# A change to a kernel

A Trainium2 kernel in raw Bass. Each change is traced through the code before it is run; then its result is given, and at the end why.

## The inputs

From the reference program:

~~~python
kernel_name = 'mk_adaln_ffn_d2_seqx_r2_a3fd0e'
~~~

The reference program's inputs, by name, type and shape:

~~~text
x: float32 [32, 128, 2048]
itok_B_3_7: int32 [32]
itok_B_0_7: int32 [32]
itok_B_2182_4065: int32 [32]
_lenS: int32 [32]
L0_cond_A: float32 [8, 2048, 16]
L0_cond_B: float32 [8, 16, 2048]
L0_ffn_up: float32 [16, 128, 512]
L0_ffn_down: float32 [16, 512, 128]
L0_ffn_perm: int32 [2048]
L1_cond_W_sess: float32 [8, 128, 256]
L1_cond_b_sess: float32 [8, 256]
L1_cond_W2: float32 [256, 128]
L1_cond_b2: float32 [128]
L1_ffn_qweight: int32 [2048, 1536]
L1_ffn_weight_scale: float32 [2048, 1]
L1_ffn_weight_zero_point: float32 [2048, 1]
L1_ffn_bias: float32 [2048]
~~~

## The kernel

This version passes the check below. Parts that the changes do not touch are left out, as marked.

~~~python
from contextlib import ExitStack
import numpy as np
import concourse.bass as bass
from concourse import mybir
F32 = mybir.dt.float32
F32R = mybir.dt.float32r
BF16 = mybir.dt.bfloat16
F16 = mybir.dt.float16
I32 = mybir.dt.int32
ALU = mybir.AluOpType
ACT = mybir.ActivationFunctionType
P = 128
B, C, D = 32, 128, 2048
NA, R = 8, 16
H, M = 16, 512
NS, HID = 8, 256
NK = D // P
GB = 4
GT = GB * C
NG = B // GB
HQ = 4
NQ = H // HQ
MT = M // P
KG = 7 * R
NIT = NQ * NG
STEPS = NIT * HQ
UNROLL = 8
LAST = STEPS // UNROLL
AHEAD = 2
KC = NK // HQ
CREDIT = 1
def earlier(i, k, lag):
    i2, k2 = i + (k - lag) // UNROLL, (k - lag) % UNROLL
    if isinstance(i, int) and not 0 <= i2 < LAST:
        return None
    return i2, k2
def step_loop(engine, body, tail):
    for k in range(UNROLL):
        body(0, k, k // HQ + AHEAD)
    with engine.Fori(1, (NG - AHEAD) // 2) as i:
        for k in range(UNROLL):
            body(i, k, 2 * i + (k // HQ + AHEAD))
    with engine.Fori((NG - AHEAD) // 2, LAST) as i:
        for k in range(UNROLL):
            body(i, k, None)
    for k in range(tail):
        body(LAST, k, None)
def wait(engine, sem, count):
    if not (isinstance(count, int) and count <= 0):
        engine.wait_ge(sem, count)
def build(nc, xT, adown, bdown, up, down, w_sess, b_sess, w2, b2, qw, dense, perm, perm_row,
          adapter, session, chan_len, time_len, ident, expand, rows, out):
    with ExitStack() as top:
        def sem(name):
            return top.enter_context(nc.semaphore(name))
        def sb(ctx, name, shape, dt):
            return ctx.enter_context(nc.sbuf_tensor(name, shape, dt))
        g_dram = nc.dram_tensor("g_parts", [H, 3, R, NA, M], BF16).ap()
        bx_dram = nc.dram_tensor("bx_parts", [NG, P, GT], BF16).ap()
        ws_dram = nc.dram_tensor("ws_parts", [NS * C + 1, 2 * HID], F32).ap()
        y_dram = nc.dram_tensor("y_rows", [NIT, P, HQ, GT], F32).ap()
        x1_dram = nc.dram_tensor("x1_rows", [NG * D, GT], F32).ap()
        ident_sb = sb(top, "ident_sb", [P, P], F32)
        rows_sb = sb(top, "rows_sb", [P, 2], F32)
        perm_sb = sb(top, "perm_sb", [P, NK], I32)
        shift = sb(top, "shift", [P, NK], I32)
        ysum = sb(top, "ysum", [P, STEPS], F32)
        dense_sb = sb(top, "dense_sb", [P, 3, NK], F32)
# ... lines 69 to 76 left out
        b2_sb = sb(st01, "b2_sb", [P, 1], F32)
        w2h = sb(st01, "w2h", [P, 2, P], F32R)
        w2l = sb(st01, "w2l", [P, 2, P], F32R)
        dwt = sb(st01, "dwt", [P, HQ, 2, MT, P], F32R)
        gw = sb(st01, "gw", [P, HQ, NA, M], BF16)
        bxw = sb(st01, "bxw", [P, 2, GT], BF16)
        xt = sb(st01, "xt", [P, 2, HQ, GT], F32)
        psum = top.enter_context(nc.psum_tensor("psum", [P, 8, 512], F32))
        s_small = sem("small_loaded")
        s_tab = sem("tables_ready")
        s_up = sem("up_loaded")
        s_bld = sem("b_loaded")
        s_apg = sem("a_rows_loaded")
        s_acol = sem("a_tiles_picked")
        s_xc = [sem(f"x_chunk_loaded{c}") for c in range(2)]
        s_xcu = sem("x_chunk_used")
        s_draw = sem("down_loaded")
        s_dpart = sem("down_part_made")
        s_gmm = sem("g_product")
        s_ghi = sem("g_high")
        s_gsp = sem("g_split")
        s_gst = sem("g_stored")
        s_bxa = sem("bx_chunk_added")
        s_bxe = sem("bx_copied")
        s_sel = sem("select_ready")
        s_bxs = sem("bx_selected")
        s_bsp = sem("bx_split")
        s_bst = sem("bx_stored")
        s_bst1 = sem("later_bx_stored")
        s_wsp = sem("w_split")
        s_wst = sem("w_stored")
        s_dhi = sem("down_high")
        s_dv = sem("vector_step")
        s_bmid = sem("bx_middle")
        s_tot = sem("y_totals")
        s_ph1 = sem("stage0_done")
        st0 = ExitStack()
        up_sb = sb(st0, "up_sb", [P, 2, M], F32)
        arow = sb(st0, "arow", [P, NK, P], F32)
        acol = sb(st0, "acol", [P, 2, P], F32)
        zrow = sb(st0, "zrow", [1, 2 * HID], F32)
        gpart = sb(st0, "gpart", [P, 3, 2, M], BF16)
        grest = sb(st0, "grest", [P, 2, M], F32)
        cmask = sb(st0, "cmask", [P, B], F32)
        w_row = sb(st0, "w_row", [P, 2, B], F32)
        wraw = sb(st0, "wraw", [P, NS, HID], F32)
        wsp = sb(st0, "wsp", [P, NS, 2, HID], F32R)
        draw0 = sb(st0, "draw0", [P, HQ, MT * P], F32)
        w2raw = sb(st0, "w2raw", [P, 2, P], F32)
        ad_i = sb(st0, "ad_i", [P, B], I32)
        se_i = sb(st0, "se_i", [P, B], I32)
        cl_i = sb(st0, "cl_i", [P, B], I32)
        tl_i = sb(st0, "tl_i", [P, B], I32)
        pr_i = sb(st0, "pr_i", [P, D], I32)
        bs_sb = sb(st0, "bs_sb", [P, 2, NS], F32)
# ... lines 132 to 154 left out
        expand_sb = sb(stb, "expand_sb", [P, P], F32)
# ... lines 156 to 162 left out
        U = [psum[:, 0:2, :], psum[:, 2:4, :]]
        DN, TX, YP, TY = (psum[:, b, :] for b in range(4, 8))
# ... lines 165 to 167 left out
        s_dld = sem("down_parts_ready")
# ... lines 169 to 174 left out
        s_gl = sem("gelu_done")
        s_gs = sem("gelu_split")
# ... lines 177 to 218 left out
        s_acc = sem("dense_product")
        s_t = sem("zero_point_applied")
        s_du = sem("scale_applied")
        s_o = sem("out_ready")
        s_os = [sem(f"out_stored{n}") for n in range(8)]
        block = top.enter_context(nc.Block())
        SMALL = 16 * 14
        def wait_y_used(eng, g, half, k):
            hh = 2 * g + half
            if k >= 4:
                wait(eng, s_yu, hh * (NK - 1) + k - 3)
            elif not (isinstance(hh, int) and hh == 0):
                if k < 3:
                    eng.wait_ge(s_yu, (hh - 1) * (NK - 1) + k + NK - 3)
                else:
                    eng.wait_ge(s_acc, hh * 8)
        def enter_stage1(eng):
            eng.wait_ge(s_ph1, 4)
        @block.sync
        def _(sp):
            for dst, src in ((perm_sb, perm), (ad_i, adapter), (se_i, session), (cl_i, chan_len),
                             (tl_i, time_len), (rows_sb, rows), (ident_sb, ident),
                             (expand_sb, expand), (pr_i, perm_row), (b2_sb, b2)):
                sp.dma_start(dst[:], src[:]).then_inc(s_small, 16)
            sp.dma_start(bs_sb[:].rearrange("p a b -> p (a b)"), b_sess[:]).then_inc(s_small, 16)
            sp.dma_start(dense_sb[:].rearrange("p a b -> p (a b)"), dense[:]).then_inc(s_small, 16)
            sp.dma_start(w2raw[:].rearrange("p a b -> p (a b)"), w2[:]).then_inc(s_small, 16)
            sp.dma_start(wraw[:], w_sess[:].rearrange("(s c) h -> c s h", c=C)).then_inc(s_small, 16)
            sp.dma_start(bcol[:], bdown.rearrange("(k p) r -> p k r", p=P)).then_inc(s_bld, 16)
            def load_chunk(g, c):
                for h in range(2):
                    row = g * D + (c * KC + h * (KC // 2)) * P
                    row = row if isinstance(row, int) else sp.snap(row)
                    wait(sp, s_xcu, 2 * (HQ * g + c) + h - 1)
                    sp.dma_start(xch[:, h, :, :],
                                 xT[bass.ds(row, KC // 2 * P), :].rearrange("(k p) t -> p k t", p=P)).then_inc(s_xc[h], 16)
            def load_up(g):
                g = g if isinstance(g, int) else sp.snap(g)
                wait(sp, s_gmm, g)
                sp.dma_start(up_sb[:].rearrange("p h m -> p (h m)"),
                             up[:, bass.ds(g * 2 * M, 2 * M)]).then_inc(s_up, 16)
            def load_down(q, dst):
                sp.dma_start(dst[:].rearrange("p a m -> p (a m)"),
                             down[:, q * HQ * MT * P:(q + 1) * HQ * MT * P]).then_inc(s_draw, 16)
            load_up(0)
            load_chunk(0, 0)
            load_down(0, draw0)
            for c in range(1, HQ):
                load_chunk(0, c)
            load_up(1)
            for c in range(HQ):
                load_chunk(1, c)
            with sp.Fori(2, H // 2) as g:
                load_up(g)
            def load_bx(g, par, free, stored):
                g = g if isinstance(g, int) else sp.snap(g)
                if not (isinstance(stored, int) and stored == 0):
                    wait(sp, s_bst1, stored)
                    sp.sem_inc(s_sp_seen, 1)
                wait(sp, s_u, free)
                sp.dma_start(bxw[:, par, :],
                             bx_dram[bass.ds(g, 1), :, :].rearrange("o p m -> (o p) m")).then_inc(s_bld1[par], 16)
            for q in range(NQ):
                for hq in range(HQ):
                    h = q * HQ + hq
                    wait(sp, s_u, 2 * (STEPS // NQ * q - HQ + 1 + hq) if q else 0)
                    if h % 2 == 0:
                        sp.wait_ge(s_gst, 48 * (h // 2 + 1))
                    for rep in range(4):
                        parts, lo, n = ((0, 2), 2 * R * rep, 2 * R) if rep < 3 else ((2, 3), 6 * R, R)
                        sp.dma_start(gw[lo:lo + n, hq, :, :].rearrange("p a m -> p (a m)"),
                                     g_dram[h, parts[0]:parts[1], :, :, :].rearrange("x r a m -> (x r) (a m)")).then_inc(s_gld[hq], 16)
                def iteration(j, par):
                    it = NG * q + 2 * j + par
                    ahead = q == 0 and not (isinstance(j, int) and j == NG // 2 - 1)
                    if ahead:
                        for c in range(2):
                            load_chunk(it + AHEAD, c)
                    if not (isinstance(j, int) and it == NIT - 1):
                        last = isinstance(j, int) and j == NG // 2 - 1 and par == 1
                        load_bx((2 * j + par + 1) % NG, 1 - par, 2 * HQ * it, 0 if q or last else 64 * it)
                    if ahead:
                        for c in range(2, HQ):
                            load_chunk(it + AHEAD, c)
                if q == 0:
                    sp.wait_ge(s_bst, 64 * AHEAD)
                    load_bx(0, 0, 0, 0)
                iteration(0, 0)
                iteration(0, 1)
                with sp.Fori(1, NG // 2 - 1) as j:
                    iteration(j, 0)
                    iteration(j, 1)
                if q + 1 < NQ:
                    if q == 0:
                        sp.wait_ge(s_bst1, 64 * (NG - AHEAD))
                    else:
                        sp.wait_ge(s_dld, HQ * (q + 1))
                    load_down(q + 1, draw)
                iteration(NG // 2 - 1, 0)
                iteration(NG // 2 - 1, 1)
            sp.wait_ge(s_ph2, 4)
            def load_half(g, half):
                for k in range(NK):
                    n = k % 4
                    it = g + NG * (k // HQ)
                    it = it if isinstance(it, int) else sp.snap(it)
                    wait(sp, s_ysp, (2 * g + half) * NK + k - 3)
                    sp.dma_start(yr[:, n, :],
                                 y_dram[bass.ds(it, 1), :, k % HQ, :].rearrange("o p t -> (o p) t")).then_inc(s_yld[n], 16)
                    if 6 <= k < 14 and not (isinstance(g, int) and g == 0 and half == 0):
                        load_x1(g, half, k - 6)
            def load_x1(g, half, n):
                row = g * D + (half - 1) * 8 * P + n * P
                row = row if isinstance(row, int) else sp.snap(row)
                if n == 0 and isinstance(g, int):
                    sp.wait_ge(s_qf, NK)
                wait(sp, s_o, (2 * g + half - 1) * 8 + n - 3)
                sp.dma_start(x1r[:, n % 4, :], x1_dram[bass.ds(row, P), :]).then_inc(s_x1l[n % 4], 16)
            load_half(0, 0)
            load_half(0, 1)
# ... lines 339 to 341 left out
            for n in range(8):
                load_x1(NG, 0, n)
            for n in range(8):
                sp.wait_ge(s_os[n], 16 * NG * 2)
        @block.gpsimd
        def _(pool):
            pool.wait_ge(s_small, SMALL)
            for k in range(NK):
                nc.gpsimd.indirect_dma_start(
                    arow[:, k, :], None, adown[:],
                    bass.IndirectOffsetOnAxis(ap=perm_sb[:, k:k + 1], axis=0)).then_inc(s_apg, 16)
            pool.wait_ge(s_apg, 16 * NK)
            pool.wait_ge(s_tab, 1)
            def gather_x(it, par, n):
                nc.gpsimd.tensor_copy(sx_idx[:, par, :], x_idx[:, bass.ds(it, 1), :].rearrange("p o h -> p (o h)")).then_inc(s_idx, 1)
                pool.wait_ge(s_idx, n)
                pool.sem_inc(s_seen, 1)
                for hq in range(HQ):
                    nc.gpsimd.indirect_dma_start(
                        xt[:, par, hq, :], None, xT[:],
                        bass.IndirectOffsetOnAxis(ap=sx_idx[:, par, hq:hq + 1], axis=0)).then_inc(s_xld[par], 16)
            def gather_w(it, par, n):
                nc.gpsimd.tensor_copy(sw_idx[:, par, :], w_idx[:, bass.ds(it, 1), :].rearrange("p o h -> p (o h)")).then_inc(s_idx, 1)
                pool.wait_ge(s_idx, n)
                pool.sem_inc(s_seen, 1)
                for b in range(GB):
                    nc.gpsimd.indirect_dma_start(
                        ws[:, par, b, :, :].rearrange("p x h -> p (x h)").bitcast(F32), None, ws_dram[:],
                        bass.IndirectOffsetOnAxis(ap=sw_idx[:, par, b:b + 1], axis=0)).then_inc(s_wld[par], 16)
            def scatter_x1(it, par, hq):
                pool.wait_ge(s_x1, HQ * it + hq + 1)
                pool.sem_inc(s_seen, 1)
                nc.gpsimd.indirect_dma_start(
                    x1_dram[:], bass.IndirectOffsetOnAxis(ap=sx_idx[:, par, hq:hq + 1], axis=0),
                    xt[:, par, hq, :], None).then_inc(s_x1st[par], 16)
# ... lines 377 to 382 left out
            def down_parts(q, hq):
                pool.wait_ge(s_draw, 16 * (q + 1))
                nc.gpsimd.tensor_copy(dwt[:, hq, 0, :, :].rearrange("p m d -> p (m d)"), draw[:, hq, :]).then_inc(s_dpart, 1)
                pool.wait_ge(s_dpart, (q - 1) * HQ + hq + 1)
                nc.gpsimd.tensor_tensor(dwt[:, hq, 1, :, :].rearrange("p m d -> p (m d)"), draw[:, hq, :],
                                        dwt[:, hq, 0, :, :].rearrange("p m d -> p (m d)").bitcast(F32),
                                        ALU.subtract).then_inc(s_dld, 1)
# ... lines 390 to 403 left out
            def store_bx(g):
                pool.wait_ge(s_bsp, g + 1)
                pool.sem_inc(s_seen, 1)
                for lo, part in ((0, 0), (32, 1), (64, 2), (96, 0)):
                    pool.dma_start(bx_dram[bass.ds(g, 1), lo:lo + 32, :].rearrange("o p t -> (o p) t"),
                                   bxp[lo:lo + 32, part, :]).then_inc(s_bst1, 16)
            for q in range(NQ):
                def pair(j):
                    for par in range(2):
                        it = NG * q + 2 * j + par
                        iteration(it, par, q if isinstance(j, int) and j == NG // 2 - 1 and par == 1 else None)
                        if q == 0 and not (isinstance(j, int) and j == NG // 2 - 1):
                            store_bx(it + AHEAD)
# ... lines 417 to 424 left out
            for k in range(NK):
                wait(pool, s_qf, k - 1)
                nc.gpsimd.indirect_dma_start(
                    qraw[:, k % 2, :], None, qw[:],
                    bass.IndirectOffsetOnAxis(ap=perm_sb[:, k:k + 1], axis=0)).then_inc(s_q[k % 2], 16)
            with pool.Fori(0, 2 * NG) as hh:
                for n in range(8):
                    row = pool.snap(hh * 8 * P + n * P)
                    pool.wait_ge(s_o, hh * 8 + n + 1)
                    pool.sem_inc(s_seen, 1)
                    pool.dma_start(out[bass.ds(row, P), :], dt_[:, n, :]).then_inc(s_os[n], 16)
        @block.tensor
        def _(pe):
            pe.wait_ge(s_bld, 16)
            def weights(g):
                pe.wait_ge(s_up, 16 * g + 16)
                pe.wait_ge(s_acol, g + 1)
                wait(pe, s_gsp, g)
                for n in range(2):
                    mm = nc.tensor.matmul(psum[:, n, :], acol[:, n, :], up_sb[:, n, :], start=True, stop=True)
                mm.then_inc(s_gmm, 1)
            def bx_chunk(g, c):
                n = HQ * g + c
                wait(pe, s_bxa, n)
                for k in range(KC):
                    h = k // (KC // 2)
                    if k % (KC // 2) == 0:
                        pe.wait_ge(s_xc[h], 16 * (n + 1))
                    mm = nc.tensor.matmul(TY, bcol[:, c * KC + k, :], xch[:, h, k % (KC // 2), :],
                                          start=(k == 0), stop=(k == KC - 1))
                    if k % (KC // 2) == KC // 2 - 1:
                        mm.then_inc(s_xcu, 1)
            def bx_select(g):
                pe.wait_ge(s_bxa, HQ * (g + 1))
                pe.wait_ge(s_sel, g + 1)
                for b in range(GB):
                    mm = nc.tensor.matmul(YP[:, b * C:(b + 1) * C], sel[:, b, :],
                                          bx_sb[:, b * C:(b + 1) * C], start=True, stop=True)
                mm.then_inc(s_bxs, 1)
            for g in range(AHEAD):
                weights(g)
                for c in range(HQ):
                    bx_chunk(g, c)
                bx_select(g)
                pe.wait_ge(s_bxe, g + 1)
            with pe.Fori(AHEAD, H // 2) as g:
                weights(g)
            pe.wait_ge(s_gsp, H // 2)
            pe.sem_inc(s_ph1, 1)
            enter_stage1(pe)
            adapters = ad_v[0:1, :, :].rearrange("p i b -> p (i b)")
            chosen = [None] * GB
            def hidden(i, k, part):
                u = U[(k + part) % 2]
                for m in range(2):
                    for b in range(GB):
                        col = (2 * part + m) * P
                        g_tile = gw[0:KG, k % HQ, bass.ds(chosen[b], 1), col:col + P].rearrange("p o m -> p (o m)")
                        mm = nc.tensor.matmul(u[:, m, b * C:(b + 1) * C], g_tile,
                                              bxw[0:KG, k // HQ, b * C:(b + 1) * C], start=True, stop=True)
                mm.then_inc(s_u, 1)
            def step(i, k, group):
                s = UNROLL * i + k
                now, dn, tx = earlier(i, k, 0), earlier(i, k, 1), earlier(i, k, 2)
                m1, m2, ty = earlier(i, k, 6), earlier(i, k, 7), earlier(i, k, 8)
                if now:
# ... lines 491 to 495 left out
                    if k < HQ:
                        pe.wait_ge(s_gld[k], 64 * (i // (NG // 2) + 1))
                    wait(pe, s_gl, 2 * s)
                    hidden(i, k, 0)
                if tx:
# ... lines 501 to 578 left out
            for b in range(B):
                pe.wait_ge(s_sd, b + 2)
                bank = b // GB
                mm = nc.tensor.matmul(psum[:, bank, b % GB * C:(b % GB + 1) * C], ones[:], sdiag[:, b % 2, :],
                                      start=True, stop=True)
                mm.then_inc(s_sm, 1)
            def dense_group(g):
                for half in range(2):
                    for k in range(NK):
                        pe.wait_ge(s_qf, k + 1)
                        pe.wait_ge(s_ysp, g * 2 * NK + half * NK + k + 1)
                        for n in range(8):
                            if k == 0:
                                if half == 0 and isinstance(g, int):
                                    pe.wait_ge(s_se, n + 1)
                                else:
                                    pe.wait_ge(s_t, g * NK + half * 8 + n - 7)
                            col = (half * 8 + n) * P
                            nc.tensor.matmul(psum[:, n, :], q_sb[:, k, col:col + P], yh[:, k % 4, :],
                                             start=(k == 0), stop=False)
                            mm = nc.tensor.matmul(psum[:, n, :], q_sb[:, k, col:col + P], yl[:, k % 4, :],
                                                  start=False, stop=(k == NK - 1))
                            if k == NK - 1:
                                mm.then_inc(s_acc, 1)
                            elif n == 7:
                                mm.then_inc(s_yu, 1)
            dense_group(0)
            with pe.Fori(1, NG) as g:
                dense_group(g)
        @block.scalar
        def _(act):
            act.wait_ge(s_wsp, 1)
            act.dma_start(ws_dram[0:NS * C, :].rearrange("(s c) h -> c s h", c=C),
                          wsp[:].rearrange("p s x h -> p s (x h)").bitcast(F32)).then_inc(s_wst, 16)
            act.dma_start(ws_dram[NS * C:NS * C + 1, :], zrow[:]).then_inc(s_wst, 16)
            def prepare(g):
                act.wait_ge(s_gmm, g + 1)
                wait(act, s_gst, 48 * g)
                nc.scalar.activation(gpart[:, 0, :, :], psum[:, 0:2, :], ACT.Copy).then_inc(s_ghi, 1)
                act.wait_ge(s_gsp, g + 1)
                for part in range(3):
                    act.dma_start(g_dram[bass.ds(2 * g, 2), part, :, :, :].rearrange("h r a m -> (r a) h m"),
                                  gpart[:, part, :, :]).then_inc(s_gst, 16)
            def bx_copy(g):
                act.wait_ge(s_bxs, g + 1)
                nc.scalar.activation(bx_sb[:], YP, ACT.Copy).then_inc(s_bxe, 1)
            for g in range(AHEAD):
                prepare(g)
                if g == 0:
                    act.wait_ge(s_draw, 16)
                    nc.scalar.activation(dwt[:, :, 0, :, :].rearrange("p h m d -> p h (m d)"), draw0[:],
                                         ACT.Copy).then_inc(s_dhi, 1)
                bx_copy(g)
                act.wait_ge(s_bsp, g + 1)
                for lo, part in ((0, 0), (32, 1), (64, 2), (96, 0)):
                    act.dma_start(bx_dram[g, lo:lo + 32, :], bxp[lo:lo + 32, part, :]).then_inc(s_bst, 16)
            with act.Fori(AHEAD, H // 2) as g:
                prepare(g)
            act.wait_ge(s_wst, 32)
            act.wait_ge(s_gst, 48 * (H // 2))
            act.sem_inc(s_ph1, 1)
            enter_stage1(act)
            def gelu(i, k, part):
                s = UNROLL * i + k
                wait(act, s_dn, s - 1)
                nc.scalar.activation(ah[:, k % 2, part, :, :], U[(k + part) % 2], ACT.Gelu)
                wait(act, s_gs, 2 * s - 1 + part)
                nc.scalar.activation(raw[:, part, :, :], U[(k + part) % 2], ACT.Gelu).then_inc(s_gl, 1)
            def step(i, k, group):
                s = UNROLL * i + k
# ... lines 649 to 653 left out
                if tx:
# ... lines 655 to 658 left out
                    dst = xch_[:, tx[1] // HQ, :, tx[1] % HQ * P:(tx[1] % HQ + 1) * P]
                    nc.scalar.activation(dst, TX.rearrange("p (b t) -> p b t", b=GB), ACT.Copy).then_inc(s_xh, 1)
                if now:
                    act.wait_ge(s_u, 2 * s + 2)
                    gelu(i, k, 1)
                if ty:
                    v = UNROLL * ty[0] + ty[1]
                    act.wait_ge(s_ty, v + 1)
                    wait(act, s_yst, 16 * v + CREDIT)
                    nc.scalar.activation(yt[:].rearrange("p a b -> p (a b)"), TY, ACT.Copy).then_inc(s_ye, 1)
                if group is not None and k % HQ == HQ - 1:
                    bx_copy(group)
# ... lines 671 to 697 left out
            def unpack(k):
                act.wait_ge(s_qb, k + 1)
                nc.scalar.activation(q_sb[:, k, :], qraw[:, k % 2, :], ACT.Copy).then_inc(s_qf, 1)
            def y_high(g, half, k):
                act.wait_ge(s_yld[k % 4], 16 * (8 * g + 4 * half + k // 4 + 1))
                wait_y_used(act, g, half, k)
                nc.scalar.activation(yh[:, k % 4, :], yr[:, k % 4, :], ACT.Copy).then_inc(s_yh, 1)
            def scale(g, half):
                for n in range(8):
                    nn = 8 * (1 - half) + n
                    act.wait_ge(s_t, (2 * g + half - 1) * 8 + n + 1)
                    nc.scalar.activation(dt_[:, n, :], dt_[:, n, :], ACT.Identity, bias=dense_sb[:, 2, nn:nn + 1],
                                         scale=dense_sb[:, 0, nn:nn + 1]).then_inc(s_du, 1)
            def half_group(g, half):
                for k in range(3):
                    y_high(g, half, k)
                scale(g, half)
                for k in range(3, NK):
                    y_high(g, half, k)
# ... lines 717 to 727 left out
        def _(dve):
            done = 0
            def own(instruction):
                nonlocal done
                done += 1
                instruction.then_inc(s_dv, 1)
            def after_own():
                dve.wait_ge(s_dv, done)
            dve.wait_ge(s_small, SMALL)
            v = nc.vector
            for g in range(NG):
                own(v.tensor_scalar(x_idx[:, :, :].rearrange("p (q g) h -> p q g h", g=NG)[:, :, g, :],
                                    perm_sb[:].rearrange("p (q h) -> p q h", h=HQ), g * D, None, ALU.add))
            for q in range(NQ):
                own(v.tensor_copy(ad_v[:, q * NG:(q + 1) * NG, :].rearrange("p g b -> p (g b)"), ad_i[:]))
            own(v.tensor_scalar(w_row[:, 0, :], se_i[:], C, rows_sb[:, 0:1], ALU.mult, ALU.add))
# ... lines 744 to 757 left out
            own(v.tensor_tensor(w2l[:], w2raw[:], w2h[:].bitcast(F32), ALU.subtract))
            v.tensor_tensor(wsp[:, :, 1, :], wraw[:], wsp[:, :, 0, :].bitcast(F32), ALU.subtract).then_inc(s_wsp, 1)
            own(v.scalar_tensor_tensor(w_row[:, 1, :], w_row[:, 0, :], float(-NS * C), cmask[:], ALU.add, ALU.mult))
            after_own()
# ... lines 762 to 765 left out
                for x in range(2):
                    own(v.scalar_tensor_tensor(bias_v[:, x, :], seq[:, n, :], bs_sb[:, x, n:n + 1],
                                               bias_v[:, x, :], ALU.mult, ALU.add))
                after_own()
            v.tensor_copy(seq[:, 0, :], seq[:, 1, :]).then_inc(s_tab, 1)
            dve.wait_ge(s_tab, 1)
            dve.wait_ge(s_apg, 16 * NK)
            base = done
            def prepare(g):
                wait(dve, s_gmm, g)
                v.tensor_copy(acol[:], arow[:, bass.ds(2 * g, 2), :]).then_inc(s_acol, 1)
                dve.wait_ge(s_ghi, g + 1)
                v.tensor_tensor(grest[:], psum[:, 0:2, :], gpart[:, 0, :, :], ALU.subtract).then_inc(s_dv, 1)
                dve.wait_ge(s_dv, 2 * g + (base + 1))
                v.tensor_copy(gpart[:, 1, :, :], grest[:]).then_inc(s_dv, 1)
                dve.wait_ge(s_dv, 2 * g + (base + 2))
                v.tensor_tensor(gpart[:, 2, :, :], grest[:], gpart[:, 1, :, :], ALU.subtract).then_inc(s_gsp, 1)
                dve.wait_ge(s_gsp, g + 1)
            def bx_add(g, c):
                n = HQ * g + c
                if c == 0:
                    wait(dve, s_bxs, g)
                    for b in range(GB):
                        a = v.tensor_scalar(sel[:, b, :], expand_sb[:], amask[:, bass.ds(g * GB + b, 1)], None, ALU.mult)
                    a.then_inc(s_sel, 1)
                    wait(dve, s_bsp, g)
                    dve.wait_ge(s_xcu, 2 * n + 2)
                    v.tensor_copy(bx_sb[:], TY).then_inc(s_bxa, 1)
                else:
                    dve.wait_ge(s_bxa, n)
                    dve.wait_ge(s_xcu, 2 * n + 2)
                    v.tensor_tensor(bx_sb[:], bx_sb[:], TY, ALU.add).then_inc(s_bxa, 1)
            def bx_parts(g):
                dve.wait_ge(s_bxe, g + 1)
                if isinstance(g, int) and g <= AHEAD:
                    wait(dve, s_bst, 64 * g)
                else:
                    dve.wait_ge(s_bst1, 64 * (g - AHEAD))
                v.tensor_copy(bxp[:, 0, :], bx_sb[:]).then_inc(s_bmid, 1)
                dve.wait_ge(s_bmid, 3 * g + 1)
                v.tensor_tensor(bx_sb[:], bx_sb[:], bxp[:, 0, :], ALU.subtract).then_inc(s_bmid, 1)
                dve.wait_ge(s_bmid, 3 * g + 2)
                v.tensor_copy(bxp[:, 1, :], bx_sb[:]).then_inc(s_bmid, 1)
                dve.wait_ge(s_bmid, 3 * g + 3)
                v.tensor_tensor(bxp[:, 2, :], bx_sb[:], bxp[:, 1, :], ALU.subtract).then_inc(s_bsp, 1)
            for g in range(AHEAD):
                prepare(g)
                for c in range(HQ):
                    bx_add(g, c)
                    if g == 0 and c == 0:
                        dve.wait_ge(s_dhi, 1)
                        v.tensor_tensor(dwt[:, :, 1, :, :].rearrange("p h m d -> p h (m d)"), draw0[:],
                                        dwt[:, :, 0, :, :].rearrange("p h m d -> p h (m d)").bitcast(F32),
                                        ALU.subtract).then_inc(s_dld, 1)
                        dve.sem_inc(s_dld, HQ - 1)
                bx_parts(g)
            with dve.Fori(AHEAD, H // 2) as g:
                prepare(g)
            dve.wait_ge(s_wsp, 1)
            dve.wait_ge(s_dld, HQ)
            dve.sem_inc(s_ph1, 1)
            enter_stage1(dve)
            def low(par, slot, done_sem):
                v.tensor_tensor(al[:, par, slot, :, :], raw[:, slot, :, :],
                                ah[:, par, slot, :, :].bitcast(F32), ALU.subtract).then_inc(done_sem, 1)
            def step(i, k, group):
                s = UNROLL * i + k
                now, dn, tx = earlier(i, k, 0), earlier(i, k, 1), earlier(i, k, 2)
                m2, ym_item = earlier(i, k, 7), earlier(i, k, 8)
                if ym_item:
# ... lines 836 to 839 left out
                    v.scalar_tensor_tensor(ym[:], permrow_f[:, bass.ds(ym_item[0] // (NG // 2) * HQ * P, HQ * P)],
                                           time_f[:, bass.ds(b, 1)], yb[:], ALU.is_lt, ALU.mult,
                                           accum_out=ysum[:, bass.ds(v3, 1)]).then_inc(s_ym, 1)
                if m2:
                    v2 = UNROLL * m2[0] + m2[1]
# ... lines 845 to 847 left out
                    dve.wait_ge(s_gh1, v2 + 1)
                    v.tensor_tensor(ml[:], raw[:, 2, :, :], mh[:].bitcast(F32), ALU.subtract).then_inc(s_gs1, 1)
                if now:
                    dve.wait_ge(s_gl, 2 * s + 1)
                    wait(dve, s_dn, s - 1)
                    low(k % 2, 0, s_gs)
                if tx:
                    j = UNROLL * tx[0] + tx[1]
                    dve.wait_ge(s_xh, j + 1)
                    cols = slice(tx[1] % HQ * P, (tx[1] % HQ + 1) * P)
                    par = tx[1] // HQ
                    v.tensor_tensor(xcl_[:, par, :, cols], TX.rearrange("p (b t) -> p b t", b=GB),
                                    xch_[:, par, :, cols].bitcast(F32), ALU.subtract).then_inc(s_xl, 1)
                if now:
                    dve.wait_ge(s_gl, 2 * s + 2)
                    low(k % 2, 1, s_gs)
                if group is not None:
                    bx_add(group, k % HQ)
                if dn:
                    j = UNROLL * dn[0] + dn[1]
                    par, hq = dn[1] // HQ, dn[1] % HQ
                    dve.wait_ge(s_dn, j + 1)
                    dve.wait_ge(s_xld[par], 16 * HQ * (dn[0] + 1))
                    v.tensor_tensor(xt[:, par, hq, :], xt[:, par, hq, :], DN, ALU.add).then_inc(s_x1, 1)
                if group is not None and k % HQ == HQ - 1:
                    bx_parts(group)
            step_loop(dve, step, 8)
            for watched, count in ((s_x1, STEPS), (s_ym, STEPS), (s_xl, STEPS), (s_gs1, STEPS)):
                dve.wait_ge(watched, count)
            dve.sem_inc(s_ph2, 1)
            dve.wait_ge(s_ph2, 4)
# ... lines 879 to 885 left out
            for b in range(B):
                wait(dve, s_sm, b - 1)
                v.tensor_scalar(sdiag[:, b % 2, :], ident_sb[:], ytot[:, b:b + 1], None, ALU.mult).then_inc(s_sd, 1)
            def bits(k):
                dve.wait_ge(s_q[k % 2], 16 * (k // 2 + 1))
                v.tensor_scalar(qraw[:, k % 2, :], qraw[:, k % 2, :], shift[:, k:k + 1], 63,
                                ALU.logical_shift_right, ALU.bitwise_and).then_inc(s_qb, 1)
            def y_low(g, half, k):
                dve.wait_ge(s_yh, (2 * g + half) * NK + k + 1)
                v.tensor_tensor(yl[:, k % 4, :], yr[:, k % 4, :], yh[:, k % 4, :].bitcast(F32),
                                ALU.subtract).then_inc(s_ysp, 1)
            def zero_point(g, half):
                last_g = g - 1 if half == 0 else g
                for n in range(8):
                    nn = 8 * (1 - half) + n
                    dve.wait_ge(s_acc, (2 * g + half - 1) * 8 + n + 1)
                    wait(dve, s_os[n], 16 * (2 * g + half - 1))
                    v.scalar_tensor_tensor(dt_[:, n, :], sum_sb[:, bass.ds(last_g, 1), :].rearrange("p o t -> p (o t)"),
                                           nzero[:, nn:nn + 1], psum[:, n, :], ALU.mult, ALU.add).then_inc(s_t, 1)
            def add_x1(g, half, n):
                e = (2 * g + half - 1) * 8 + n
                dve.wait_ge(s_du, e + 1)
                dve.wait_ge(s_x1l[n % 4], 16 * (2 * (2 * g + half - 1) + n // 4 + 1))
                v.tensor_tensor(dt_[:, n, :], dt_[:, n, :], x1r[:, n % 4, :], ALU.add).then_inc(s_o, 1)
            def half_group(g, half):
                for k in range(3):
                    y_low(g, half, k)
                zero_point(g, half)
                for k in range(3, NK):
                    y_low(g, half, k)
                    if 5 <= k < 13:
                        add_x1(g, half, k - 5)
# ... lines 918 to 929 left out
def kernel(x, itok_B_3_7, itok_B_0_7, itok_B_2182_4065, _lenS, L0_cond_A, L0_cond_B, L0_ffn_up, L0_ffn_down,
# ... lines 931 to 934 left out
    def spread(a):
        a = np.asarray(a)
        return np.ascontiguousarray(np.broadcast_to(a[None, :], (P, a.shape[0])))
    def columns(a):
        return np.asarray(a).reshape(NK, P).T
# ... lines 940 to 967 left out
    args = {name: nc.dram_tensor(name, a.shape, mybir.dt.from_np(a.dtype), kind="ExternalInput").ap()
            for name, a in arrays.items()}
    out = nc.dram_tensor("out", [NG * D, GT], F32, kind="ExternalOutput").ap()
# ... lines 971 to 974 left out
~~~

## The check

Each version is built for the chip and then run in the instruction-level simulator with its race detector on. The run must end, and the outputs must be finite and agree with the reference within bounds. A version can fail by a data race, a semaphore race, a deadlock, NaN or inf, wrong values, a read of memory that it has not written, or a refusal by the build. The simulator fills memory that was never written with NaN and refuses most reads of bytes that still belong to an earlier tile. The race detector takes semaphore waits and drains, with what follows from them, as order. Queue order serves between TensorE's matmuls and transposes, except in the row-tile case below; on another engine it does not order a compute instruction's write after an earlier compute instruction's read, whatever the distance. It also counts as data races, when nothing orders them, two engines on one PSUM bank and 32-partition quadrant, reads included; two matmuls from different row tiles of one tiling mode into one bank and quadrant; and two Pool instructions in which different Q7 cores both read or both write the same 16 partitions, the cores being counted from each operand's start partition. A wait on an engine's compute instruction covers its earlier compute instructions. Most reads of SBUF or PSUM bytes last written under another tensor's name are refused, padding included.

## Change 1, to the kernel above

~~~diff
--- before.py
+++ after.py
@@ -45,6 +45,14 @@
             body(i, k, None)
     for k in range(tail):
         body(LAST, k, None)
+def stage0_order(chunk, select, weights):
+    pairs = {2: (0, 1), 3: (2,), 4: (3, 4), 5: (5, 6), 6: (7,)}
+    for n in range(AHEAD * HQ):
+        chunk(n // HQ, n % HQ)
+        for pair in pairs.get(n, ()):
+            weights(pair)
+        if n % HQ == HQ - 1:
+            select(n // HQ)
 def wait(engine, sem, count):
     if not (isinstance(count, int) and count <= 0):
         engine.wait_ge(sem, count)
@@ -84,7 +92,8 @@
         psum = top.enter_context(nc.psum_tensor("psum", [P, 8, 512], F32))
         s_small = sem("small_loaded")
         s_tab = sem("tables_ready")
-        s_up = sem("up_loaded")
+        s_perm = sem("perm_loaded")
+        s_up = [sem(f"up_loaded{n}") for n in range(2)]
         s_bld = sem("b_loaded")
         s_apg = sem("a_rows_loaded")
         s_acol = sem("a_tiles_picked")
@@ -111,11 +120,11 @@
         s_tot = sem("y_totals")
         s_ph1 = sem("stage0_done")
         st0 = ExitStack()
-        up_sb = sb(st0, "up_sb", [P, 2, M], F32)
+        up_sb = sb(st0, "up_sb", [P, 2, 2, M], F32)
         arow = sb(st0, "arow", [P, NK, P], F32)
-        acol = sb(st0, "acol", [P, 2, P], F32)
+        acol = sb(st0, "acol", [P, 2, 2, P], F32)
         zrow = sb(st0, "zrow", [1, 2 * HID], F32)
-        gpart = sb(st0, "gpart", [P, 3, 2, M], BF16)
+        gpart = sb(st0, "gpart", [P, 2, 3, 2, M], BF16)
         grest = sb(st0, "grest", [P, 2, M], F32)
         cmask = sb(st0, "cmask", [P, B], F32)
         w_row = sb(st0, "w_row", [P, 2, B], F32)
@@ -222,7 +231,7 @@
         s_o = sem("out_ready")
         s_os = [sem(f"out_stored{n}") for n in range(8)]
         block = top.enter_context(nc.Block())
-        SMALL = 16 * 14
+        SMALL = 16 * 13
         def wait_y_used(eng, g, half, k):
             hh = 2 * g + half
             if k >= 4:
@@ -236,14 +245,7 @@
             eng.wait_ge(s_ph1, 4)
         @block.sync
         def _(sp):
-            for dst, src in ((perm_sb, perm), (ad_i, adapter), (se_i, session), (cl_i, chan_len),
-                             (tl_i, time_len), (rows_sb, rows), (ident_sb, ident),
-                             (expand_sb, expand), (pr_i, perm_row), (b2_sb, b2)):
-                sp.dma_start(dst[:], src[:]).then_inc(s_small, 16)
-            sp.dma_start(bs_sb[:].rearrange("p a b -> p (a b)"), b_sess[:]).then_inc(s_small, 16)
-            sp.dma_start(dense_sb[:].rearrange("p a b -> p (a b)"), dense[:]).then_inc(s_small, 16)
-            sp.dma_start(w2raw[:].rearrange("p a b -> p (a b)"), w2[:]).then_inc(s_small, 16)
-            sp.dma_start(wraw[:], w_sess[:].rearrange("(s c) h -> c s h", c=C)).then_inc(s_small, 16)
+            sp.dma_start(perm_sb[:], perm[:]).then_inc(s_perm, 16)
             sp.dma_start(bcol[:], bdown.rearrange("(k p) r -> p k r", p=P)).then_inc(s_bld, 16)
             def load_chunk(g, c):
                 for h in range(2):
@@ -252,24 +254,21 @@
                     wait(sp, s_xcu, 2 * (HQ * g + c) + h - 1)
                     sp.dma_start(xch[:, h, :, :],
                                  xT[bass.ds(row, KC // 2 * P), :].rearrange("(k p) t -> p k t", p=P)).then_inc(s_xc[h], 16)
-            def load_up(g):
-                g = g if isinstance(g, int) else sp.snap(g)
-                wait(sp, s_gmm, g)
-                sp.dma_start(up_sb[:].rearrange("p h m -> p (h m)"),
-                             up[:, bass.ds(g * 2 * M, 2 * M)]).then_inc(s_up, 16)
+            def load_up(n):
+                wait(sp, s_gmm, n - 1)
+                sp.dma_start(up_sb[:, n % 2, :, :].rearrange("p h m -> p (h m)"),
+                             up[:, n * 2 * M:(n + 1) * 2 * M]).then_inc(s_up[n % 2], 16)
             def load_down(q, dst):
                 sp.dma_start(dst[:].rearrange("p a m -> p (a m)"),
                              down[:, q * HQ * MT * P:(q + 1) * HQ * MT * P]).then_inc(s_draw, 16)
-            load_up(0)
-            load_chunk(0, 0)
-            load_down(0, draw0)
-            for c in range(1, HQ):
-                load_chunk(0, c)
-            load_up(1)
-            for c in range(HQ):
-                load_chunk(1, c)
-            with sp.Fori(2, H // 2) as g:
-                load_up(g)
+            for n in range(AHEAD * HQ):
+                load_chunk(n // HQ, n % HQ)
+                if n == 1:
+                    load_down(0, draw0)
+                    load_up(0)
+                    load_up(1)
+                elif 2 <= n:
+                    load_up(n)
             def load_bx(g, par, free, stored):
                 g = g if isinstance(g, int) else sp.snap(g)
                 if not (isinstance(stored, int) and stored == 0):
@@ -292,14 +291,11 @@
                     it = NG * q + 2 * j + par
                     ahead = q == 0 and not (isinstance(j, int) and j == NG // 2 - 1)
                     if ahead:
-                        for c in range(2):
+                        for c in range(HQ):
                             load_chunk(it + AHEAD, c)
                     if not (isinstance(j, int) and it == NIT - 1):
                         last = isinstance(j, int) and j == NG // 2 - 1 and par == 1
                         load_bx((2 * j + par + 1) % NG, 1 - par, 2 * HQ * it, 0 if q or last else 64 * it)
-                    if ahead:
-                        for c in range(2, HQ):
-                            load_chunk(it + AHEAD, c)
                 if q == 0:
                     sp.wait_ge(s_bst, 64 * AHEAD)
                     load_bx(0, 0, 0, 0)
@@ -345,7 +341,7 @@
                 sp.wait_ge(s_os[n], 16 * NG * 2)
         @block.gpsimd
         def _(pool):
-            pool.wait_ge(s_small, SMALL)
+            pool.wait_ge(s_perm, 16)
             for k in range(NK):
                 nc.gpsimd.indirect_dma_start(
                     arow[:, k, :], None, adown[:],
@@ -437,11 +433,13 @@
         def _(pe):
             pe.wait_ge(s_bld, 16)
             def weights(g):
-                pe.wait_ge(s_up, 16 * g + 16)
+                par = g % 2
+                pe.wait_ge(s_up[par], 16 * (g // 2 + 1))
                 pe.wait_ge(s_acol, g + 1)
-                wait(pe, s_gsp, g)
+                wait(pe, s_gsp, g - 1)
                 for n in range(2):
-                    mm = nc.tensor.matmul(psum[:, n, :], acol[:, n, :], up_sb[:, n, :], start=True, stop=True)
+                    mm = nc.tensor.matmul(psum[:, 2 * par + n, :], acol[:, par, n, :], up_sb[:, par, n, :],
+                                          start=True, stop=True)
                 mm.then_inc(s_gmm, 1)
             def bx_chunk(g, c):
                 n = HQ * g + c
@@ -457,18 +455,14 @@
             def bx_select(g):
                 pe.wait_ge(s_bxa, HQ * (g + 1))
                 pe.wait_ge(s_sel, g + 1)
+                if isinstance(g, int) and g < AHEAD:
+                    wait(pe, s_bxe, g)
                 for b in range(GB):
                     mm = nc.tensor.matmul(YP[:, b * C:(b + 1) * C], sel[:, b, :],
                                           bx_sb[:, b * C:(b + 1) * C], start=True, stop=True)
                 mm.then_inc(s_bxs, 1)
-            for g in range(AHEAD):
-                weights(g)
-                for c in range(HQ):
-                    bx_chunk(g, c)
-                bx_select(g)
-                pe.wait_ge(s_bxe, g + 1)
-            with pe.Fori(AHEAD, H // 2) as g:
-                weights(g)
+            stage0_order(bx_chunk, bx_select, weights)
+            pe.wait_ge(s_bxe, AHEAD)
             pe.wait_ge(s_gsp, H // 2)
             pe.sem_inc(s_ph1, 1)
             enter_stage1(pe)
@@ -607,33 +601,43 @@
                 dense_group(g)
         @block.scalar
         def _(act):
-            act.wait_ge(s_wsp, 1)
-            act.dma_start(ws_dram[0:NS * C, :].rearrange("(s c) h -> c s h", c=C),
-                          wsp[:].rearrange("p s x h -> p s (x h)").bitcast(F32)).then_inc(s_wst, 16)
-            act.dma_start(ws_dram[NS * C:NS * C + 1, :], zrow[:]).then_inc(s_wst, 16)
+            for dst, src in ((ad_i, adapter), (rows_sb, rows), (expand_sb, expand), (se_i, session),
+                             (cl_i, chan_len), (tl_i, time_len), (ident_sb, ident), (b2_sb, b2)):
+                act.dma_start(dst[:], src[:]).then_inc(s_small, 16)
+            act.dma_start(pr_i[:], perm_row[:]).then_inc(s_small, 16)
+            act.dma_start(bs_sb[:].rearrange("p a b -> p (a b)"), b_sess[:]).then_inc(s_small, 16)
+            act.dma_start(dense_sb[:].rearrange("p a b -> p (a b)"), dense[:]).then_inc(s_small, 16)
+            act.dma_start(w2raw[:].rearrange("p a b -> p (a b)"), w2[:]).then_inc(s_small, 16)
+            act.dma_start(wraw[:], w_sess[:].rearrange("(s c) h -> c s h", c=C)).then_inc(s_small, 16)
             def prepare(g):
+                par = g % 2
                 act.wait_ge(s_gmm, g + 1)
-                wait(act, s_gst, 48 * g)
-                nc.scalar.activation(gpart[:, 0, :, :], psum[:, 0:2, :], ACT.Copy).then_inc(s_ghi, 1)
+                wait(act, s_gst, 48 * (g - 1))
+                nc.scalar.activation(gpart[:, par, 0, :, :], psum[:, 2 * par:2 * par + 2, :], ACT.Copy).then_inc(s_ghi, 1)
                 act.wait_ge(s_gsp, g + 1)
                 for part in range(3):
-                    act.dma_start(g_dram[bass.ds(2 * g, 2), part, :, :, :].rearrange("h r a m -> (r a) h m"),
-                                  gpart[:, part, :, :]).then_inc(s_gst, 16)
+                    act.dma_start(g_dram[2 * g:2 * g + 2, part, :, :, :].rearrange("h r a m -> (r a) h m"),
+                                  gpart[:, par, part, :, :]).then_inc(s_gst, 16)
             def bx_copy(g):
                 act.wait_ge(s_bxs, g + 1)
                 nc.scalar.activation(bx_sb[:], YP, ACT.Copy).then_inc(s_bxe, 1)
-            for g in range(AHEAD):
-                prepare(g)
-                if g == 0:
+            def chunk(g, c):
+                if (g, c) == (0, 1):
                     act.wait_ge(s_draw, 16)
                     nc.scalar.activation(dwt[:, :, 0, :, :].rearrange("p h m d -> p h (m d)"), draw0[:],
                                          ACT.Copy).then_inc(s_dhi, 1)
+                if (g, c) == (1, 1):
+                    act.wait_ge(s_wsp, 1)
+                    act.dma_start(ws_dram[0:NS * C, :].rearrange("(s c) h -> c s h", c=C),
+                                  wsp[:].rearrange("p s x h -> p s (x h)").bitcast(F32)).then_inc(s_wst, 16)
+                    act.dma_start(ws_dram[NS * C:NS * C + 1, :], zrow[:]).then_inc(s_wst, 16)
+            def select(g):
                 bx_copy(g)
                 act.wait_ge(s_bsp, g + 1)
                 for lo, part in ((0, 0), (32, 1), (64, 2), (96, 0)):
                     act.dma_start(bx_dram[g, lo:lo + 32, :], bxp[lo:lo + 32, part, :]).then_inc(s_bst, 16)
-            with act.Fori(AHEAD, H // 2) as g:
-                prepare(g)
+            stage0_order(chunk, select, prepare)
+            act.wait_ge(s_bst, 64 * AHEAD)
             act.wait_ge(s_wst, 32)
             act.wait_ge(s_gst, 48 * (H // 2))
             act.sem_inc(s_ph1, 1)
@@ -734,6 +738,7 @@
             def after_own():
                 dve.wait_ge(s_dv, done)
             dve.wait_ge(s_small, SMALL)
+            dve.wait_ge(s_perm, 16)
             v = nc.vector
             for g in range(NG):
                 own(v.tensor_scalar(x_idx[:, :, :].rearrange("p (q g) h -> p q g h", g=NG)[:, :, g, :],
@@ -769,17 +774,20 @@
                 after_own()
             v.tensor_copy(seq[:, 0, :], seq[:, 1, :]).then_inc(s_tab, 1)
             dve.wait_ge(s_tab, 1)
-            dve.wait_ge(s_apg, 16 * NK)
             base = done
             def prepare(g):
-                wait(dve, s_gmm, g)
-                v.tensor_copy(acol[:], arow[:, bass.ds(2 * g, 2), :]).then_inc(s_acol, 1)
+                par = g % 2
+                part = gpart[:, par, :, :, :]
+                if g == 0:
+                    dve.wait_ge(s_apg, 16 * NK)
+                wait(dve, s_gmm, g - 1)
+                v.tensor_copy(acol[:, par, :, :], arow[:, 2 * g:2 * g + 2, :]).then_inc(s_acol, 1)
                 dve.wait_ge(s_ghi, g + 1)
-                v.tensor_tensor(grest[:], psum[:, 0:2, :], gpart[:, 0, :, :], ALU.subtract).then_inc(s_dv, 1)
+                v.tensor_tensor(grest[:], psum[:, 2 * par:2 * par + 2, :], part[:, 0, :, :], ALU.subtract).then_inc(s_dv, 1)
                 dve.wait_ge(s_dv, 2 * g + (base + 1))
-                v.tensor_copy(gpart[:, 1, :, :], grest[:]).then_inc(s_dv, 1)
+                v.tensor_copy(part[:, 1, :, :], grest[:]).then_inc(s_dv, 1)
                 dve.wait_ge(s_dv, 2 * g + (base + 2))
-                v.tensor_tensor(gpart[:, 2, :, :], grest[:], gpart[:, 1, :, :], ALU.subtract).then_inc(s_gsp, 1)
+                v.tensor_tensor(part[:, 2, :, :], grest[:], part[:, 1, :, :], ALU.subtract).then_inc(s_gsp, 1)
                 dve.wait_ge(s_gsp, g + 1)
             def bx_add(g, c):
                 n = HQ * g + c
@@ -808,19 +816,15 @@
                 v.tensor_copy(bxp[:, 1, :], bx_sb[:]).then_inc(s_bmid, 1)
                 dve.wait_ge(s_bmid, 3 * g + 3)
                 v.tensor_tensor(bxp[:, 2, :], bx_sb[:], bxp[:, 1, :], ALU.subtract).then_inc(s_bsp, 1)
-            for g in range(AHEAD):
-                prepare(g)
-                for c in range(HQ):
-                    bx_add(g, c)
-                    if g == 0 and c == 0:
-                        dve.wait_ge(s_dhi, 1)
-                        v.tensor_tensor(dwt[:, :, 1, :, :].rearrange("p h m d -> p h (m d)"), draw0[:],
-                                        dwt[:, :, 0, :, :].rearrange("p h m d -> p h (m d)").bitcast(F32),
-                                        ALU.subtract).then_inc(s_dld, 1)
-                        dve.sem_inc(s_dld, HQ - 1)
-                bx_parts(g)
-            with dve.Fori(AHEAD, H // 2) as g:
-                prepare(g)
+            def chunk(g, c):
+                bx_add(g, c)
+                if (g, c) == (0, 1):
+                    dve.wait_ge(s_dhi, 1)
+                    v.tensor_tensor(dwt[:, :, 1, :, :].rearrange("p h m d -> p h (m d)"), draw0[:],
+                                    dwt[:, :, 0, :, :].rearrange("p h m d -> p h (m d)").bitcast(F32),
+                                    ALU.subtract).then_inc(s_dld, 1)
+                    dve.sem_inc(s_dld, HQ - 1)
+            stage0_order(chunk, bx_parts, prepare)
             dve.wait_ge(s_wsp, 1)
             dve.wait_ge(s_dld, HQ)
             dve.sem_inc(s_ph1, 1)
@@ -858,9 +862,6 @@
                     par = tx[1] // HQ
                     v.tensor_tensor(xcl_[:, par, :, cols], TX.rearrange("p (b t) -> p b t", b=GB),
                                     xch_[:, par, :, cols].bitcast(F32), ALU.subtract).then_inc(s_xl, 1)
-                if now:
-                    dve.wait_ge(s_gl, 2 * s + 2)
-                    low(k % 2, 1, s_gs)
                 if group is not None:
                     bx_add(group, k % HQ)
                 if dn:
@@ -869,6 +870,9 @@
                     dve.wait_ge(s_dn, j + 1)
                     dve.wait_ge(s_xld[par], 16 * HQ * (dn[0] + 1))
                     v.tensor_tensor(xt[:, par, hq, :], xt[:, par, hq, :], DN, ALU.add).then_inc(s_x1, 1)
+                if now:
+                    dve.wait_ge(s_gl, 2 * s + 2)
+                    low(k % 2, 1, s_gs)
                 if group is not None and k % HQ == HQ - 1:
                     bx_parts(group)
             step_loop(dve, step, 8)
~~~

### Trace

1. Hunks in order.
- `stage0_order` is new: it fixes the order of chunks, selects and `weights` for PE, ACT and DVE.
- `s_up` becomes two semaphores; `s_perm` is new.
- `up_sb`, `acol` and `gpart` gain a parity dimension (+4, +1 and +4 to 6 KiB per partition).
- `SMALL` goes from 14 to 13 loads.
- SP: the small loads leave, `load_up` waits on `s_gmm` n-1, the loads are reordered, and in stage 1 all four chunks precede `load_bx`.
- Pool waits on `s_perm`.
- PE: `weights` alternates banks 0-1 and 2-3 and waits `s_gsp` g-1; `bx_select` takes the `s_bxe` wait.
- ACT: issues 13 small loads, `prepare` waits `s_gst` 48*(g-1), the `ws_dram` stores move to chunk (1,1).
- DVE: waits `s_perm`; `prepare` by parity; `s_apg` wait moves; the dwt low part moves to (0,1); `low(k % 2, 1, s_gs)` moves after the x1 add.

2. Small loads. ACT issues eight in the loop, then `pr_i`, `bs_sb`, `dense_sb`, `w2raw`, `wraw`: 13, so 208 = 16*13 is the full total. `perm_sb` has its own 16, awaited by Pool before the gather and by DVE before `x_idx`. ACT issues them before any wait, so DVE's `s_wsp` is reachable. Closed.

3. Can stage 0 deadlock? PE order is: chunk 0, 1, 2, w0, w1, chunk 3, w2, select 0, chunk 4, w3, w4, chunk 5, w5, w6, chunk 6, w7, chunk 7, select 1.
- SP, n=1: chunk 1, down, up0, up1 (`s_gmm` ≥ -1 and 0 are skipped).
- n=2: chunk 2 waits `s_xcu` 3 and 4, which chunk 1 gives; up2 waits `s_gmm` 1, which w0 gives after chunk 2.
- n=4: up4 waits 3, from w2, before w4 is needed.
- n=6: chunk 6 waits `s_xcu` 11 and 12, from chunk 5; up6 waits 5, from w4. PE stands at w6 then, after chunk 5.
- n=7: chunk 7 waits 13 and 14, from chunk 6; up7 waits 6, from w5. Then w7 runs.
DVE and ACT share the order. ACT at (0,1) waits `s_draw` 16, loaded at n=1; DVE's `s_dhi` follows. At the select, DVE's `bx_parts(0)` waits `s_bxe` 1, which ACT gives after prepare 2. No cycle.

4. Are the two-slot buffers safe at the matmuls? `up_sb[n % 2]` is reloaded after `s_gmm` ≥ n-1, meaning weights n-2 has finished with that slot. Each `s_up[par]` therefore has one load in flight per wait: w2 waits `s_up[0]` ≥ 32, and the second load of slot 0 started only after w0. `acol[par]` is rewritten after `wait(dve, s_gmm, g - 1)`, likewise. PSUM banks `2*par` are rewritten after `s_gsp` ≥ g-1, which is DVE's last read of group g-2; ACT's read precedes it through `s_ghi`. TY is bank 7 and YP bank 6, so the banks stay apart. Closed.

5. `gpart` slots. ACT does:
`wait(act, s_gst, 48 * (g - 1))`, then the Copy into `gpart[:, par, 0]`, then three stores each `.then_inc(s_gst, 16)`.
- g=0: the wait is skipped; stores A0, A1, A2 are issued from slot 0.
- g=1: 48*0 is skipped; stores B0, B1, B2 are issued from slot 1. Up to six stores are in flight on one semaphore.
- g=2: waits `s_gst` ≥ 48, then overwrites slot 0, which A0-A2 read.
Do 48 counts mean that A has landed? Six stores can contribute 96. Does something else order A before B? B is issued after `s_gsp` ≥ 2, which comes from DVE and asks nothing of A. `s_gmm` ≥ 3 comes from w2, which waits `s_up`, `s_acol` and `s_gsp` ≥ 1; none of these follows a store. The Trainium skill's DMA page says completion is not FIFO per issuing engine and that two DMAs in flight on one semaphore can fill each other's count; it asks for one semaphore per in-flight slot. So B's increments can help meet 48 while part of A still reads `gpart[:, 0]`. The old code waited 48*g, the total issued so far, so the value was exact.

6. The middle and end. At g=4, the wait is 144, with groups 0..3 issued for up to 192; the same ambiguity holds. At g=7 it is 288 of 336. The final `act.wait_ge(s_gst, 48 * (H // 2))` = 384 is the full total and is exact, but too late for the earlier slot reuse.

7. A second reader of the same count: SP does `sp.wait_ge(s_gst, 48 * (h // 2 + 1))` and then reads `g_dram[h, ...]`. In the printed code SP comes there after `load_up(7)`, without a wait on `s_ph1`. At h=0 it waits for 48, while several groups' stores have been issued unordered. Formerly group g+1 was not stored until 48*(g+1) had arrived, so the partial counts were exact. Now these are ambiguous too, with the DRAM read depending on them.

8. `gpart` parts 1 and 2, written by DVE, follow `s_ghi` ≥ g+1 and so rest on the same ACT wait. `grest` is reused after `s_gsp`, on DVE's own waits. Nothing more there.

9. The bx path. PE's old wait `s_bxe` g+1 is gone after each select; `bx_select(1)` now waits `s_bxe` 1 before writing YP. DVE's `bx_add(1, 0)` waits `s_bsp` 1 before overwriting `bx_sb`, after `s_bxe`. For `bxp`, `bx_parts(1)` waits `s_bst` 64, with only group 0's stores issued since group 1's need `s_bsp` 2: exact. Closed.

10. The `ws_dram` stores wait `s_wsp` 1, and ACT still waits `s_wst` 32 before `s_ph1`. `arow` is read after `s_apg` 256 in prepare 0, and later prepares follow. Closed.

11. Stage 1. Moving `low(…, 1)` after `bx_add` and the x1 add makes PE's down step for the same s later; the add waits only on the previous item j = s-1. SP's `load_bx` for it+1 now follows chunk 3, whose waits need chunk 2 consumed, within iteration `it`. PE's step lines are partly left out, so the place of its chunks cannot be read; no cycle shows in the printed lines.

12. Weighing. Synchronisation counts in steps 2 to 4 and 9 close. The fault is the shared `s_gst` with two groups of stores in flight: from g=2 a wait of 48 can be met by different increments, independently of the data. The consequent unordered write over `gpart` is the same fault seen as a data race, ranked second, because the ambiguous wait itself is met first. The forecast is a semaphore race at ACT's `s_gst` wait, or SP's.

Verdict before the run: it fails with a semaphore race (chance of passing: 9 in 100).

### Result

The version failed with a semaphore race.

~~~text
SemaphoreRace: Activation (I-8988) waits for semaphore $116 g_stored >= 48, which can be met by Activation (I-8977) (incremented it to 16), Activation (I-8978) (incremented it to 32), Activation (I-8979) (incremented it to 48) and also by Activation (I-8983) (incremented it to 64), Activation (I-8984) (incremented it to 80), Activation (I-8985) (incremented it to 96): on hardware the wait may pass after either.
~~~

## Trying a fix

Steps 5 to 7 found this fault. I-8977 to I-8979 are group 0's stores, I-8983 to I-8985 group 1's, and I-8988 is group 2's Copy waiting for 48. Each `gpart` slot needs its own count, for ACT's reuse and SP's `g_dram` reads alike.

~~~diff
--- before.py
+++ after.py
@@ -105,5 +105,5 @@
         s_ghi = sem("g_high")
         s_gsp = sem("g_split")
-        s_gst = sem("g_stored")
+        s_gst = [sem(f"g_stored{n}") for n in range(2)]
         s_bxa = sem("bx_chunk_added")
         s_bxe = sem("bx_copied")
@@ -283,5 +283,5 @@
                     wait(sp, s_u, 2 * (STEPS // NQ * q - HQ + 1 + hq) if q else 0)
                     if h % 2 == 0:
-                        sp.wait_ge(s_gst, 48 * (h // 2 + 1))
+                        sp.wait_ge(s_gst[h // 2 % 2], 48 * (h // 4 + 1))
                     for rep in range(4):
                         parts, lo, n = ((0, 2), 2 * R * rep, 2 * R) if rep < 3 else ((2, 3), 6 * R, R)
@@ -613,10 +613,10 @@
                 par = g % 2
                 act.wait_ge(s_gmm, g + 1)
-                wait(act, s_gst, 48 * (g - 1))
+                wait(act, s_gst[par], 48 * (g // 2))
                 nc.scalar.activation(gpart[:, par, 0, :, :], psum[:, 2 * par:2 * par + 2, :], ACT.Copy).then_inc(s_ghi, 1)
                 act.wait_ge(s_gsp, g + 1)
                 for part in range(3):
                     act.dma_start(g_dram[2 * g:2 * g + 2, part, :, :, :].rearrange("h r a m -> (r a) h m"),
-                                  gpart[:, par, part, :, :]).then_inc(s_gst, 16)
+                                  gpart[:, par, part, :, :]).then_inc(s_gst[par], 16)
             def bx_copy(g):
                 act.wait_ge(s_bxs, g + 1)
@@ -640,5 +640,6 @@
             act.wait_ge(s_bst, 64 * AHEAD)
             act.wait_ge(s_wst, 32)
-            act.wait_ge(s_gst, 48 * (H // 2))
+            for n in range(2):
+                act.wait_ge(s_gst[n], 48 * (H // 4))
             act.sem_inc(s_ph1, 1)
             enter_stage1(act)
~~~

Before group g reuses its slot, `s_gst[par]` has received stores from exactly g // 2 groups, so ACT's wait takes the full total. For SP, group g+2's increments follow ACT's wait for group g's. Each parity ends at 192. The patch adds one semaphore; an unprinted use of `s_gst` would break. The reordered stage 1, partly unprinted, may hide a second fault. A pass is the likelier outcome. Chance of passing: 79 in 100.

The patched version passed the check.

The pass confirms that separate counts per slot end the ambiguity, at ACT's reuse of `gpart` and at SP's reads of `g_dram`; the patched version was not run on a chip. The patch cures the fault: each wait now counts only its own slot's stores. The stores of two successive groups may still overlap, so nothing of the change is given up. The hunks were not run separately, so none is proven alone. The printed code shows no other place to mend.

## Why change 1 failed

A count on a semaphore names no DMA. By the Trainium skill's DMA page, completion is not FIFO per issuing engine, and it asks for one semaphore per in-flight slot; a wait for the total issued so far, as in the old code, is exact too. Before the change, `wait(act, s_gst, 48 * g)` kept one group's stores in flight at a time. A chip could be harmed: ACT could overwrite `gpart[:, 0]` while a group 0 store still reads it. That harm was not run.

The trace in hindsight. Step 5 decided it, and the forecast of a semaphore race at ACT's wait came true. One number is imprecise: step 1's "+4 to 6 KiB" for `gpart`; the added slot is 3*2*512*2 bytes, exactly 6 KiB. Step 7 named a second ambiguous wait, SP's on `s_gst`; the message does not show it, and the patched version does not have it, since SP's wait is changed with the rest. The patched version's pass settles for the simulator the deadlock questions of steps 3 and 11, as the patch leaves those orders as they were. Step 11 rested partly on left-out lines and said so.

To carry over. When a buffer that DMAs store from goes from one slot to two and the wait is relaxed by one group, check whether a later group's stores can supply the awaited count. They can unless their increments are ordered after the wait or after the increments that it counts. Where they can, a semaphore per slot keeps the overlap, and every other waiter on that count needs the same recount.
